# A change to a kernel

A Trainium2 kernel in raw Bass. Each change is traced through the code before it is run; then its result is given, and at the end why.

## The inputs

From the reference program:

~~~python
kernel_name = 'mk_adj_resnorm_d2_adj_r2_fd17ea'
_drawn_inputs = setup_inputs
def setup_inputs(seed: int=0):
    np.random.seed(seed)
    _w = jnp.asarray
    def _rec_inputs():
        import jax
        import jax.numpy as jnp
        _gk = jax.random.key(seed)
        x = -0.000125 + 0.9999 * jax.random.normal(jax.random.fold_in(_gk, 1), (8, 1024, 256), jnp.float32)
        _a = jax.random.bernoulli(jax.random.fold_in(_gk, 2), 0.00390625, (1024, 1024))
        _af = _a.astype(jnp.float32)
        adj = _af
        return (x, adj)
    x, adj = _rec_inputs()
    def _L0_gnn_setup():
        import jax, jax.numpy as jnp
        import numpy as np
        ALPHA = 0.2
        key = jax.random.key(seed)
        k0, k1, k2, k3 = jax.random.split(key, 4)
        B, N, C, F = (64, 512, 256, 256)
        x = jax.random.normal(k0, (B, N, C), dtype=jnp.float32)
        W = jax.random.normal(k1, (C, F), dtype=jnp.float32) * (1.414 / np.sqrt(C + F))
        a = jax.random.normal(k2, (2 * F, 1), dtype=jnp.float32) * (1.414 / np.sqrt(2 * F + 1))
        beta = jnp.ones((1,), dtype=jnp.float32)
        mask = (jax.random.uniform(k3, (N, N)) < 0.3).astype(jnp.float32)
        return {'x': x, 'W': W, 'a': a, 'beta': beta, 'mask': mask}
    _L0_gnn_all = _L0_gnn_setup()
    _L0_gnn_in = {k: v for k, v in _L0_gnn_all.items() if k in ('W', 'a', 'beta')}
    del _L0_gnn_all
    def _L1_gnn_setup():
        import jax, jax.numpy as jnp
        import numpy as np
        B, N, F_IN, F_OUT = (16, 1024, 256, 256)
        key = jax.random.key(seed)
        k1, k2, k3 = jax.random.split(key, 3)
        x = jax.random.normal(k1, (B, N, F_IN), dtype=jnp.float32)
        adj = jax.random.uniform(k2, (N, N), dtype=jnp.float32)
        bound = np.sqrt(6.0 / F_OUT)
        weight = jax.random.uniform(k3, (F_IN, F_OUT), dtype=jnp.float32, minval=-bound, maxval=bound)
        bias = jnp.zeros((F_OUT,), dtype=jnp.float32)
        return {'x': x, 'adj': adj, 'weight': weight, 'bias': bias}
    _L1_gnn_all = _L1_gnn_setup()
    _L1_gnn_in = {k: v for k, v in _L1_gnn_all.items() if k in ('weight', 'bias')}
    del _L1_gnn_all
    return {'x': x, 'adj': adj, 'L0_gnn_W': _L0_gnn_in['W'], 'L0_gnn_a': _L0_gnn_in['a'], 'L0_gnn_beta': _L0_gnn_in['beta'], 'L1_gnn_weight': _L1_gnn_in['weight'], 'L1_gnn_bias': _L1_gnn_in['bias']}
def setup_inputs(seed=0):
    import zlib
    import numpy as np
    out = dict(_drawn_inputs(seed))
    spreads = {'L1_gnn_bias': (0.0, 0.1)}
    factors = {'L0_gnn_a': 6.23}
    for name, (base, spread) in spreads.items():
        noise = np.random.default_rng([zlib.crc32(name.encode()), seed]).standard_normal(out[name].shape)
        drawn = base * np.exp(spread * noise) if base else spread * noise
        out[name] = jnp.asarray(drawn.astype(out[name].dtype))
    for name, factor in factors.items():
        out[name] = (out[name] * factor).astype(out[name].dtype)
    return out
~~~

## The kernel

This version passes the check below.

~~~python
from contextlib import ExitStack
import concourse.bass as bass
import concourse.mybir as mybir
F32 = mybir.dt.float32
F32R = mybir.dt.float32r
ALU = mybir.AluOpType
ACT = mybir.ActivationFunctionType
AXX = mybir.AxisListType.X
P = 128
B, N, D = 8, 1024, 256
T = N // P
C = D // P
NT = B * T
PAIRS = T // 2
HALF = T // 2 * P
SLOPE = 0.2
EPS = 1e-5
TINY = 1.2e-38
ZR = 2
SR = 2
XS = 2 * T
def build(nc, x, xT, adj, adjT, W0, a, beta, W1, bias, out):
    with ExitStack() as ctx:
        def sb(name, shape, dt=F32):
            return ctx.enter_context(nc.sbuf_tensor(name, shape, dt))
        def pb(name):
            return ctx.enter_context(nc.psum_tensor(name, [P, 512], F32))
        def sem(name):
            return ctx.enter_context(nc.semaphore(name))
        def rings(columns):
            return [columns[:, i, :] for i in range(columns.shape[1])]
        adj_sb = sb("adj_sb", [P, T, N])
        adjT_hi = sb("adjT_hi", [P, T, N], F32R)
        adjT_lo = sb("adjT_lo", [P, T, N], F32R)
        w0_hi = sb("w0_hi", [P, C, D], F32R)
        w0_lo = sb("w0_lo", [P, C, D], F32R)
        w1_hi = sb("w1_hi", [P, C, D], F32R)
        w1_lo = sb("w1_lo", [P, C, D], F32R)
        ident = sb("ident", [P, P])
        beta_ident = sb("beta_ident", [P, P])
        bias_bc = sb("bias_bc", [P, D])
        beta_bc = sb("beta_bc", [P, 1])
        deg = sb("deg", [P, T])
        deg_pos = sb("deg_pos", [P, T])
        dis = sb("dis", [P, T])
        neg_half = sb("neg_half", [P, T // 2])
        neg_one = sb("neg_one", [P, 2])
        ones = sb("ones", [P, 1])
        rest_sum = sb("rest_sum", [P, T])
        rest_any = sb("rest_any", [P, T])
        rest_max = sb("rest_max", [1, 1])
        need_rest = sb("need_rest", [1, 1], mybir.dt.int32)
        xT_sb = sb("xT_sb", [P, 2, C, 2 * P])
        xs_hi = sb("xs_hi", [P, C, 2 * P], F32R)
        xs_lo = sb("xs_lo", [P, C, 2 * P], F32R)
        h_hi = sb("h_hi", [P, 2, T, D], F32R)
        h_lo = sb("h_lo", [P, 2, T, D], F32R)
        s12 = sb("s12", [P, 2, T, 2])
        s2b = sb("s2b", [P, N])
        score = sb("score", [P, ZR, N])
        prob = sb("prob", [P, N])
        pt_hi = sb("pt_hi", [P, T, P], F32R)
        pt_lo = sb("pt_lo", [P, T, P], F32R)
        elu = sb("elu", [P, D])
        (row_max, neg_max, row_sum, inv_sum, var_eps, rstd, mean_rstd, shift) = rings(
            sb("per_row", [P, 8, SR]))
        o_var_eps, o_rstd, o_mean_rstd, o_shift = rings(sb("o_per_row", [P, 4, 2]))
        stats = sb("stats", [P, SR, 6])
        mv = sb("mv", [P, SR, 2])
        x1 = sb("x1", [P, XS, D])
        x1s_hi = sb("x1s_hi", [P, 2, D], F32R)
        x1s_lo = sb("x1s_lo", [P, 2, D], F32R)
        gt_hi = sb("gt_hi", [P, 2, C, HALF], F32R)
        gt_lo = sb("gt_lo", [P, 2, C, HALF], F32R)
        o_stats = sb("o_stats", [P, 2, 6])
        o_mv = sb("o_mv", [P, 2, 2])
        v12 = sb("v12", [P, C, 2])
        w0_raw = s2b[:, 0:C * D].rearrange("p (c d) -> p c d", c=C)
        a_bc = s2b[:, C * D:C * D + 2 * D]
        w1_raw = score[:, 1, 0:C * D].rearrange("p (c d) -> p c d", c=C)
        products = prob[:, :].rearrange("p (v d) -> p v d", v=2 * C)
        adjT_raw = [x1[:, T + 4 * k:T + 4 * k + 4, :].rearrange("p s d -> p (s d)") for k in range(2)]
        bank_pt = [pb("bank_pt0"), pb("bank_pt1")]
        bank_att = pb("bank_att")
        bank_mix = pb("bank_mix")
        bank_acc = [pb(f"bank_acc{i}") for i in range(4)]
        x_in = [sem(f"x_in{s}") for s in range(XS // 2)]
        out_done = [sem(f"out_done{s}") for s in range(XS // 2)]
        xT_in = [sem(f"xT_in{q}") for q in range(2)]
        adj_in = [sem(f"adj_in{t}") for t in range(T)]
        adjT_in = [sem(f"adjT_in{k}") for k in range(2)]
        w0_in, w1_in, bias_in, beta_in, a_in = (
            sem("w0_in"), sem("w1_in"), sem("bias_in"), sem("beta_in"), sem("a_in"))
        const_done = sem("const_done")
        v_done, w0_rounded, w1_rounded, w_split = sem("v_done"), sem("w0_rounded"), sem("w1_rounded"), sem("w_split")
        beta_done = sem("beta_done")
        adjT_rounded, adjT_split, adjT_checked = sem("adjT_rounded"), sem("adjT_split"), sem("adjT_checked")
        rest_any_done, rest_count_done, rest_max_done, need_rest_ready = (
            sem("rest_any_done"), sem("rest_count_done"), sem("rest_max_done"), sem("need_rest_ready"))
        deg_done, deg_clamped, deg_rooted, dis_ready = (
            sem("deg_done"), sem("deg_clamped"), sem("deg_rooted"), sem("dis_ready"))
        x_rounded, x_split = sem("x_rounded"), sem("x_split")
        h_done, h_rounded, h_split = sem("h_done"), sem("h_rounded"), sem("h_split")
        s_ready, s2row_done, s2b_ready = sem("s_ready"), sem("s2row_done"), sem("s2b_ready")
        z_ready, leaky_done, max_done, negmax_done = (
            sem("z_ready"), sem("leaky_done"), sem("max_done"), sem("negmax_done"))
        exp_done, prob_ready = sem("exp_done"), sem("prob_ready")
        pt_done, pt_rounded, pt_split = sem("pt_done"), sem("pt_rounded"), sem("pt_split")
        att_done, eu_done, em_done, elu_done = sem("att_done"), sem("eu_done"), sem("em_done"), sem("elu_done")
        r_done, stats_done, mv_done, ve_done = sem("r_done"), sem("stats_done"), sem("mv_done"), sem("ve_done")
        rstd_done, x1_ready, x1b_done = sem("rstd_done"), sem("x1_ready"), sem("x1b_done")
        mean_rstd_done, shift_done = sem("mean_rstd_done"), sem("shift_done")
        omean_rstd_done, oshift_done = sem("omean_rstd_done"), sem("oshift_done")
        x1s_done = sem("x1s_done")
        x1s_rounded, x1s_split, x1s_used = sem("x1s_rounded"), sem("x1s_split"), sem("x1s_used")
        gt_rounded, gt_split, product_done = sem("gt_rounded"), sem("gt_split"), sem("product_done")
        acc_done, r2_done, ostats_done, omv_done, ove_done, orstd_done, result_ready = (
            sem("acc_done"), sem("r2_done"), sem("ostats_done"), sem("omv_done"), sem("ove_done"),
            sem("orstd_done"), sem("result_ready"))
        def wait(eng, signal, count):
            if not isinstance(count, int) or count > 0:
                eng.wait_ge(signal, count)
        def live(b, t, shift=0):
            return not isinstance(b, int) or 0 <= T * b + t + shift < NT
        def batch_live(b):
            return not isinstance(b, int) or 0 <= b < B
        def steps(eng, step):
            for g in range(-T // 2, T):
                step(g // T, g // T // 2, g // T % 2, g % T)
            with eng.Fori(0, (B - 2) // 2) as i:
                for b, half, u in ((i * 2 + 1, i, 1), (i * 2 + 2, i + 1, 0)):
                    for t in range(T):
                        step(b, half, u, t)
            for b in (B - 1, B):
                for t in range(T):
                    step(b, b // 2, b % 2, t)
        def x0_part(buffer, q):
            return buffer[:, q // 2, :, q % 2 * 2 * P:(q % 2 + 1) * 2 * P]
        def deg_group(b, t):
            return {-1: 0, 2: 1}.get(T * b + t) if isinstance(b, int) else None
        def slot(u, t, shift=0):
            return (T * u + t + shift) % XS
        def adjT_step(b, t):
            k = T * b + t + 1 if isinstance(b, int) else -1
            return k if 0 <= k < T else None
        def deg_steps(b, t):
            g = T * b + t if isinstance(b, int) else T
            return (0, 1) if g == -T // 2 else (g + T // 2 + 1,) if -T // 2 < g < T // 2 - 1 else ()
        block = ctx.enter_context(nc.Block())
        @block.sync
        def _(sp):
            def load_xT(b, q):
                m = b * PAIRS + q
                wait(sp, h_done, m - 1)
                sp.dma_start(xT_sb[:, q % 2, :, :], xT[m]).then_inc(xT_in[q % 2], 16)
            def load_x(b, u, q):
                s = slot(u, 2 * q)
                sp.dma_start(x1[:, s:s + 2, :], x[b * PAIRS + q]).then_inc(x_in[s // 2], 16)
            def round_(b, half_before, u):
                for c, q in ((b + 1, 2), (b + 1, 3), (b + 2, 0), (b + 2, 1)):
                    if batch_live(c):
                        load_xT(c, q)
                for q in range(PAIRS):
                    s = slot(1 - u, 2 * q)
                    if batch_live(b - 1):
                        sp.wait_ge(result_ready, (b - 1) * PAIRS + q + 2)
                        sp.dma_start(out[(b - 1) * PAIRS + q], x1[:, s:s + 2, :]).then_inc(out_done[s // 2], 16)
                for q in range(PAIRS):
                    s = slot(1 - u, 2 * q)
                    if batch_live(b - 1) and batch_live(b + 1):
                        sp.wait_ge(out_done[s // 2], (half_before + 1) * 16)
                        load_x(b + 1, 1 - u, q)
            load_xT(0, 0)
            sp.dma_start(w0_raw, W0).then_inc(w0_in, 16)
            sp.dma_start(a_bc, a.to_broadcast([P, 2 * D])).then_inc(a_in, 16)
            load_xT(0, 1)
            sp.dma_start(beta_bc[:, :], beta.to_broadcast([P, 1])).then_inc(beta_in, 16)
            sp.dma_start(w1_raw, W1).then_inc(w1_in, 16)
            sp.dma_start(bias_bc[:, :], bias.to_broadcast([P, D])).then_inc(bias_in, 16)
            for t in range(1):
                sp.dma_start(adj_sb[:, t, :], adj[t]).then_inc(adj_in[t], 16)
            load_xT(0, 2)
            load_xT(0, 3)
            for t in range(1, T):
                sp.dma_start(adj_sb[:, t, :], adj[t]).then_inc(adj_in[t], 16)
            for k in range(2):
                sp.dma_start(adjT_raw[k], adjT[k]).then_inc(adjT_in[k], 16)
            load_x(0, 0, 0)
            load_xT(1, 0)
            load_xT(1, 1)
            for q in range(1, PAIRS):
                load_x(0, 0, q)
            for k in range(2, T):
                if k in (3, 4):
                    load_xT(1, k - 1)
                sp.wait_ge(adjT_checked, k - 1)
                sp.dma_start(adjT_raw[k % 2], adjT[k]).then_inc(adjT_in[k % 2], 16)
            sp.wait_ge(adjT_checked, T)
            for q in range(PAIRS):
                load_x(1, 1, q)
            load_xT(2, 0)
            load_xT(2, 1)
            with sp.Fori(0, (B - 4) // 2) as i:
                round_(i * 2 + 1, i, 1)
                round_(i * 2 + 2, i, 0)
            for b in range(B - 3, B + 1):
                round_(b, (b - 1) // 2, b % 2)
            for s in range(XS // 2):
                sp.wait_ge(out_done[s], 16 * (B // 2))
        @block.gpsimd
        def _(pool):
            pool.memset(neg_half[:, :], -0.5).then_inc(omean_rstd_done, 1)
            pool.memset(neg_one[:, :], -1.0).then_inc(result_ready, 1)
            pool.memset(ones[:, :], 1.0)
            pool.memset(ident[:, :], 0.0).then_inc(const_done, 1)
            pool.wait_ge(const_done, 1)
            pool.affine_select(out=ident[:, :], in_=ident[:, :], compare_op=ALU.not_equal, fill=1.0, base=0,
                               pattern=[[-1, P]], channel_multiplier=1).then_inc(const_done, 1)
            pool.wait_ge(const_done, 2)
            def rest_of_x(b, q):
                pool.wait_ge(x_rounded, b * PAIRS + q + 1)
                pool.tensor_tensor(xs_lo[:, :, :], xT_sb[:, q % 2, :, :], xs_hi[:, :, :].bitcast(F32),
                                   ALU.subtract).then_inc(x_split, 1)
            def step(b, half, u, t):
                n = b * T + t
                if batch_live(b + 1) and t < 4:
                    rest_of_x(b + 1, t)
                if live(b, t, -2):
                    k, s = (t - 2) % T, slot(u, t, -2)
                    wait(pool, x1s_used, n - 3)
                    if isinstance(b, int) and n in (2, 6):
                        pool.wait_ge(dis_ready, n // 4 + 1)
                    pool.wait_ge(x1_ready, n - 1)
                    if live(b, t, -1):
                        pool.wait_ge(r_done, n)
                    pool.tensor_tensor(elu[:, :], x1[:, s, :], dis[:, k:k + 1].to_broadcast([P, D]),
                                       ALU.mult).then_inc(x1s_done, 1)
                    pool.wait_ge(x1s_rounded, n - 1)
                    pool.wait_ge(x1s_done, n - 1)
                    pool.tensor_tensor(x1s_lo[:, t % 2, :], elu[:, :], x1s_hi[:, t % 2, :].bitcast(F32),
                                       ALU.subtract).then_inc(x1s_split, 1)
                if live(b, t, -1):
                    k = (t - 1) % SR
                    one = slice(k, k + 1)
                    pool.wait_ge(ve_done, n)
                    pool.tensor_tensor(rstd[:, one], var_eps[:, one], neg_half[:, 0:1], ALU.pow).then_inc(rstd_done, 1)
                    pool.wait_ge(rstd_done, n)
                    pool.tensor_tensor(mean_rstd[:, one], mv[:, k, 0:1], rstd[:, one],
                                       ALU.mult).then_inc(mean_rstd_done, 1)
                    pool.wait_ge(mean_rstd_done, n)
                    pool.tensor_tensor(shift[:, one], mean_rstd[:, one], neg_one[:, 0:1],
                                       ALU.mult).then_inc(shift_done, 1)
                if batch_live(b - 1) and t >= 4:
                    m = (b - 1) * PAIRS + t - 3
                    pool.wait_ge(result_ready, m)
                    pool.wait_ge(ove_done, m)
                    pool.tensor_tensor(o_rstd[:, :], o_var_eps[:, :], neg_half[:, 0:2], ALU.pow).then_inc(orstd_done, 1)
                    pool.wait_ge(orstd_done, m)
                    pool.tensor_tensor(o_mean_rstd[:, :], o_mv[:, :, 0], o_rstd[:, :],
                                       ALU.mult).then_inc(omean_rstd_done, 1)
                    pool.wait_ge(omean_rstd_done, m + 1)
                    pool.tensor_tensor(o_shift[:, :], o_mean_rstd[:, :], neg_one[:, :], ALU.mult).then_inc(oshift_done, 1)
                if live(b, t, -2):
                    s = slot(u, t, -2)
                    if isinstance(b, int) and n == 2:
                        pool.wait_ge(bias_in, 16)
                    pool.wait_ge(x1s_split, n - 1)
                    pool.tensor_tensor(x1[:, s, :], x1[:, s, :], bias_bc[:, :], ALU.add).then_inc(x1b_done, 1)
                if live(b, t, 2):
                    k = (t + 2) % SR
                    pool.wait_ge(max_done, n + 3)
                    pool.tensor_tensor(neg_max[:, k:k + 1], row_max[:, k:k + 1], neg_one[:, 0:1],
                                       ALU.mult).then_inc(negmax_done, 1)
                if live(b, t):
                    s = slot(u, t)
                    pool.wait_ge(x_in[s // 2], (half + 1) * 16)
                    pool.wait_ge(elu_done, n + 1)
                    pool.tensor_tensor(x1[:, s, :], x1[:, s, :], elu[:, :], ALU.add).then_inc(r_done, 1)
                i = deg_group(b, t)
                if i is not None:
                    cols = slice(4 * i, 4 * i + 4)
                    pool.wait_ge(deg_clamped, i + 1)
                    pool.tensor_tensor(dis[:, cols], deg[:, cols], neg_half[:, :], ALU.pow).then_inc(deg_rooted, 1)
            steps(pool, step)
        @block.scalar
        def _(act):
            act.wait_ge(w0_in, 16)
            nc.scalar.activation(w0_hi[:, :, :], w0_raw, ACT.Copy).then_inc(w0_rounded, 1)
            def round_h(b, par, q):
                act.wait_ge(h_done, b * PAIRS + q + 1)
                nc.scalar.activation(h_hi[:, par, 2 * q:2 * q + 2, :], bank_mix[:, :].rearrange(
                    "p (j d) -> p j d", j=2), ACT.Copy).then_inc(h_rounded, 1)
            def normalize_out(b, u, q):
                act.wait_ge(oshift_done, b * PAIRS + q + 1)
                for i in range(2):
                    s = slot(u, 2 * q + i)
                    last = nc.scalar.activation(x1[:, s, :], x1[:, s, :], ACT.Identity,
                                                scale=o_rstd[:, i:i + 1], bias=o_shift[:, i:i + 1])
                last.then_inc(result_ready, 1)
            def round_gt(b, i):
                if i == 0:
                    act.wait_ge(acc_done, b + 1)
                else:
                    act.wait_ge(x1s_used, b * T + T)
                for c in range(C):
                    nc.scalar.activation(gt_hi[:, i, c, :], bank_acc[2 * i + c][:, :], ACT.Copy).then_inc(gt_rounded, 1)
            def copy_s2(b, i):
                if i == 0:
                    wait(act, z_ready, b * T)
                act.wait_ge(s2row_done, b * 2 + i + 1)
                nc.scalar.activation(s2b[:, i * HALF:(i + 1) * HALF], bank_mix[:, :], ACT.Copy).then_inc(s2b_ready, 1)
            for q in range(PAIRS):
                act.wait_ge(h_done, q + 1)
                nc.scalar.activation(h_hi[:, 0, 2 * q:2 * q + 2, :], bank_acc[q][:, :].rearrange(
                    "p (j d) -> p j d", j=2), ACT.Copy).then_inc(h_rounded, 1)
            act.wait_ge(w1_in, 16)
            nc.scalar.activation(w1_hi[:, :, :], w1_raw, ACT.Copy).then_inc(w1_rounded, 1)
            def step(b, half, u, t):
                n = b * T + t
                if live(b, t, -2):
                    k, s = (t - 2) % T, slot(u, t, -2)
                    if isinstance(b, int) and n in (2, 6):
                        act.wait_ge(dis_ready, n // 4 + 1)
                    wait(act, x1s_used, n - 3)
                    act.wait_ge(x1_ready, n - 1)
                    nc.scalar.activation(x1s_hi[:, t % 2, :], x1[:, s, :], ACT.Copy,
                                         scale=dis[:, k:k + 1]).then_inc(x1s_rounded, 1)
                if batch_live(b - 1) and t == 2:
                    round_gt(b - 1, 0)
                if live(b, t, 1):
                    k = (t + 1) % SR
                    wait(act, pt_done, n * 2 + 2)
                    act.wait_ge(negmax_done, n + 2)
                    nc.scalar.activation(prob[:, :], score[:, k % ZR, :], ACT.Exp,
                                         bias=neg_max[:, k:k + 1],
                                         accum_out=row_sum[:, k:k + 1]).then_inc(exp_done, 1)
                if batch_live(b + 1) and t == 5:
                    copy_s2(b + 1, 0)
                if live(b, t):
                    act.wait_ge(att_done, n + 1)
                    wait(act, r_done, n)
                    if live(b, t, -2):
                        act.wait_ge(x1s_split, n - 1)
                    nc.scalar.activation(elu[:, :], bank_att[:, 0:D], ACT.Exp,
                                         scale=inv_sum[:, t % SR:t % SR + 1]).then_inc(eu_done, 1)
                if batch_live(b + 1) and t < 4:
                    round_h(b + 1, 1 - u, t)
                if batch_live(b + 1) and t == 5:
                    copy_s2(b + 1, 1)
                if live(b, t, 1):
                    for i in range(2):
                        act.wait_ge(pt_done, n * 2 + 3 + i)
                        nc.scalar.activation(pt_hi[:, 4 * i:4 * i + 4, :], bank_pt[i][:, :].rearrange(
                            "p (k q) -> p k q", k=4), ACT.Copy).then_inc(pt_rounded, 1)
                if live(b, t, -1):
                    k, s = (t - 1) % SR, slot(u, t, -1)
                    act.wait_ge(shift_done, n)
                    nc.scalar.activation(x1[:, s, :], x1[:, s, :], ACT.Identity, scale=rstd[:, k:k + 1],
                                         bias=shift[:, k:k + 1]).then_inc(x1_ready, 1)
                if batch_live(b - 1) and t >= 4:
                    normalize_out(b - 1, 1 - u, t - 4)
                if live(b, t, 3):
                    tz = (t + 3) % T
                    par = u if t + 3 < T else 1 - u
                    if tz == 0:
                        act.wait_ge(s2b_ready, b * 2 + 4)
                    if isinstance(b, int) and n == -2:
                        act.wait_ge(w_split, 2)
                    wait(act, exp_done, n + 2)
                    nc.scalar.activation(score[:, (t + 3) % ZR, :], s2b[:, :], ACT.Identity,
                                         bias=s12[:, par, tz, 0:1]).then_inc(z_ready, 1)
                if batch_live(b - 1) and t == 2:
                    round_gt(b - 1, 1)
                k = adjT_step(b, t)
                if k is not None:
                    act.wait_ge(adjT_split, k + 1)
                    nc.scalar.activation(adjT_raw[k % 2], adjT_lo[:, k, :].bitcast(F32), ACT.Abs,
                                         accum_out=rest_sum[:, k:k + 1]).then_inc(adjT_checked, 1)
            steps(act, step)
        @block.vector
        def _(dve):
            dve.memset(row_max[:, :], 0.0)
            dve.wait_ge(w0_in, 16)
            dve.wait_ge(a_in, 16)
            for c in range(C):
                for j in range(2):
                    last = dve.tensor_tensor_reduce(out=products[:, 2 * c + j, :], in0=w0_raw[:, c, :], in1=a_bc[:, j * D:(j + 1) * D],
                                                    scale=1.0, scalar=0.0, op0=ALU.mult, op1=ALU.add,
                                                    accum_out=v12[:, c, j:j + 1])
            last.then_inc(v_done, 1)
            dve.wait_ge(w0_rounded, 1)
            dve.tensor_tensor(w0_lo[:, :, :], w0_raw, w0_hi[:, :, :].bitcast(F32), ALU.subtract).then_inc(w_split, 1)
            def split_x(b, q):
                m = b * PAIRS + q
                dve.wait_ge(xT_in[q % 2], (b * 2 + q // 2 + 1) * 16)
                if isinstance(b, int) and b == 0:
                    dve.tensor_copy(x0_part(gt_hi, q), xT_sb[:, q % 2, :, :]).then_inc(x_rounded, 1)
                    dve.wait_ge(x_rounded, m + 1)
                    dve.tensor_tensor(x0_part(gt_lo, q), xT_sb[:, q % 2, :, :],
                                      x0_part(gt_hi, q).bitcast(F32), ALU.subtract).then_inc(x_split, 1)
                else:
                    dve.wait_ge(h_done, m)
                    dve.tensor_copy(xs_hi[:, :, :], xT_sb[:, q % 2, :, :]).then_inc(x_rounded, 1)
            def rest_of_h(b, par, q, bank):
                dve.wait_ge(h_rounded, b * PAIRS + q + 1)
                dve.tensor_tensor(h_lo[:, par, 2 * q:2 * q + 2, :], bank[:, :].rearrange("p (j d) -> p j d", j=2),
                                  h_hi[:, par, 2 * q:2 * q + 2, :].bitcast(F32), ALU.subtract).then_inc(h_split, 1)
            def rest_of_gt(b, i):
                for c in range(C):
                    dve.wait_ge(gt_rounded, b * 4 + 2 * i + c + 1)
                    dve.tensor_tensor(gt_lo[:, i, c, :], bank_acc[2 * i + c][:, :], gt_hi[:, i, c, :].bitcast(F32),
                                      ALU.subtract).then_inc(gt_split, 1)
            def residual(b, u, q):
                if q == 0:
                    dve.wait_ge(x1b_done, b * T + T)
                dve.wait_ge(product_done, b * PAIRS + q + 1)
                for j in range(2):
                    m = 2 * q + j
                    s = slot(u, m)
                    dve.scalar_tensor_tensor(out=x1[:, s, :], in0=bank_mix[:, j * D:(j + 1) * D],
                                             scalar=dis[:, m:m + 1], in1=x1[:, s, :], op0=ALU.mult,
                                             op1=ALU.add).then_inc(r2_done, 1)
            def step(b, half, u, t):
                n = b * T + t
                out_pair = batch_live(b - 1) and t >= 4
                if batch_live(b + 1) and t == 0:
                    split_x(b + 1, 0)
                if batch_live(b - 1) and t == 2:
                    rest_of_gt(b - 1, 0)
                if batch_live(b - 1) and t == 3:
                    rest_of_gt(b - 1, 1)
                if out_pair:
                    q = t - 4
                    residual(b - 1, 1 - u, q)
                    for i in range(2):
                        s = slot(1 - u, 2 * q + i)
                        dve.wait_ge(r2_done, b * T - T + 2 * q + i + 1)
                        dve.bn_stats(o_stats[:, i, :], x1[:, s, :]).then_inc(ostats_done, 1)
                    dve.wait_ge(omean_rstd_done, b * PAIRS - PAIRS + q + 1)
                    dve.wait_ge(ostats_done, b * T - T + 2 * q + 2)
                if live(b, t, -1):
                    dve.wait_ge(stats_done, n)
                if live(b, t, 2):
                    k = (t + 2) % ZR
                    dve.wait_ge(z_ready, n + 3)
                    dve.scalar_tensor_tensor(out=score[:, k, :], in0=score[:, k, :], scalar=SLOPE,
                                             in1=score[:, k, :], op0=ALU.mult, op1=ALU.max).then_inc(leaky_done, 1)
                if out_pair:
                    for i in range(2):
                        dve.bn_aggr(o_mv[:, i, :], o_stats[:, i, :]).then_inc(omv_done, 1)
                    dve.wait_ge(omv_done, b * T - T + 2 * q + 2)
                    dve.tensor_scalar(o_var_eps[:, :], o_mv[:, :, 1], EPS, None, ALU.add).then_inc(ove_done, 1)
                if live(b, t, -1):
                    k = (t - 1) % SR
                    dve.bn_aggr(mv[:, k, :], stats[:, k, :]).then_inc(mv_done, 1)
                    if live(b, t, 2):
                        dve.wait_ge(leaky_done, n + 3)
                    dve.wait_ge(mv_done, n)
                    dve.tensor_scalar(var_eps[:, k:k + 1], mv[:, k, 1:2], EPS, None, ALU.add).then_inc(ve_done, 1)
                if live(b, t, 1):
                    k, m = (t + 1) % SR, (t + 1) % T
                    dve.wait_ge(exp_done, n + 2)
                    dve.reciprocal(inv_sum[:, k:k + 1], row_sum[:, k:k + 1])
                    if isinstance(b, int) and n == -1:
                        dve.wait_ge(beta_done, 1)
                    dve.scalar_tensor_tensor(out=prob[:, m * P:(m + 1) * P], in0=beta_ident[:, :],
                                             scalar=row_sum[:, k:k + 1], in1=prob[:, m * P:(m + 1) * P],
                                             op0=ALU.mult, op1=ALU.add).then_inc(prob_ready, 1)
                if live(b, t, 2):
                    k = (t + 2) % SR
                    m = (t + 2) % T
                    if isinstance(b, int) and n + 2 < T:
                        dve.wait_ge(adj_in[m], 16)
                    if not live(b, t, -1):
                        dve.wait_ge(leaky_done, n + 3)
                    dve.tensor_tensor_reduce(out=score[:, k % ZR, :], in0=score[:, k % ZR, :], in1=adj_sb[:, m, :],
                                             scale=1.0, scalar=-3.4e38, op0=ALU.mult, op1=ALU.max,
                                             accum_out=row_max[:, k:k + 1]).then_inc(max_done, 1)
                if live(b, t):
                    dve.wait_ge(eu_done, n + 1)
                    dve.tensor_scalar(elu[:, :], elu[:, :], 1.0, -1.0,
                                      ALU.min, ALU.add).then_inc(em_done, 1)
                if batch_live(b + 1) and live(b, t) and t < 4:
                    dve.tensor_copy(s12[:, 1 - u, 2 * t:2 * t + 2, :],
                                    bank_att[:, D:D + 4].rearrange("p (j v) -> p j v", v=2)).then_inc(s_ready, 1)
                if live(b, t):
                    e = elu[:, :]
                    dve.wait_ge(em_done, n + 1)
                    dve.scalar_tensor_tensor(out=e, in0=bank_att[:, 0:D], scalar=inv_sum[:, t % SR:t % SR + 1],
                                             in1=e, op0=ALU.mult, op1=ALU.max).then_inc(elu_done, 1)
                if live(b, t, 1):
                    for i in range(2):
                        dve.wait_ge(pt_rounded, n * 2 + 3 + i)
                        dve.tensor_tensor(pt_lo[:, 4 * i:4 * i + 4, :], bank_pt[i][:, :].rearrange(
                            "p (k q) -> p k q", k=4), pt_hi[:, 4 * i:4 * i + 4, :].bitcast(F32),
                            ALU.subtract).then_inc(pt_split, 1)
                if batch_live(b + 1) and t < 4:
                    rest_of_h(b + 1, 1 - u, t, bank_mix)
                if batch_live(b + 1) and t < 3:
                    split_x(b + 1, t + 1)
                if live(b, t):
                    k = t % SR
                    dve.wait_ge(r_done, n + 1)
                    dve.bn_stats(stats[:, k, :], x1[:, slot(u, t), :]).then_inc(stats_done, 1)
                k = adjT_step(b, t)
                if k is not None:
                    dve.wait_ge(adjT_in[k % 2], 16 * (k // 2 + 1))
                    dve.tensor_copy(adjT_hi[:, k, :], adjT_raw[k % 2]).then_inc(adjT_rounded, 1)
                    dve.wait_ge(adjT_rounded, k + 1)
                    dve.tensor_tensor(adjT_lo[:, k, :], adjT_raw[k % 2], adjT_hi[:, k, :].bitcast(F32),
                                      ALU.subtract).then_inc(adjT_split, 1)
                for m in deg_steps(b, t):
                    dve.wait_ge(adj_in[m], 16)
                    dve.reduce_sum(deg[:, m:m + 1], adj_sb[:, m, :], AXX).then_inc(deg_done, 1)
                i = deg_group(b, t)
                if i is not None:
                    cols = slice(4 * i, 4 * i + 4)
                    dve.wait_ge(deg_done, 4 * i + 4)
                    dve.tensor_scalar(deg_pos[:, cols], deg[:, cols], 0.0, None, ALU.is_gt)
                    dve.tensor_scalar(deg[:, cols], deg[:, cols], TINY, None, ALU.max).then_inc(deg_clamped, 1)
                i = deg_group(b, t - 1)
                if i is not None:
                    cols = slice(4 * i, 4 * i + 4)
                    dve.wait_ge(deg_rooted, i + 1)
                    dve.tensor_tensor(dis[:, cols], dis[:, cols], deg_pos[:, cols], ALU.mult).then_inc(dis_ready, 1)
                if isinstance(b, int) and T * b + t == T - 1:
                    dve.wait_ge(adjT_checked, T)
                    dve.tensor_scalar(rest_any[:, :], rest_sum[:, :], 0.0, None, ALU.not_equal).then_inc(rest_any_done, 1)
                    dve.wait_ge(rest_count_done, 1)
                    dve.reduce_max(rest_max[:, :], bank_mix[0:1, 0:T], AXX).then_inc(rest_max_done, 1)
                    dve.wait_ge(rest_max_done, 1)
                    dve.tensor_scalar(need_rest[:, :], rest_max[:, :], 0.0, None, ALU.is_gt).then_inc(need_rest_ready, 1)
            for q in range(PAIRS):
                split_x(0, q)
                if q:
                    rest_of_h(0, 0, q - 1, bank_acc[q - 1])
            dve.wait_ge(h_done, PAIRS)
            dve.tensor_copy(s12[:, 0, :, :], bank_mix[:, 0:2 * T].rearrange("p (j v) -> p j v", v=2)).then_inc(s_ready, PAIRS)
            rest_of_h(0, 0, PAIRS - 1, bank_acc[PAIRS - 1])
            dve.wait_ge(w1_rounded, 1)
            dve.tensor_tensor(w1_lo[:, :, :], w1_raw, w1_hi[:, :, :].bitcast(F32), ALU.subtract).then_inc(w_split, 1)
            dve.wait_ge(const_done, 2)
            dve.wait_ge(beta_in, 16)
            dve.tensor_scalar(beta_ident[:, :], ident[:, :], beta_bc[:, :], None, ALU.mult).then_inc(beta_done, 1)
            steps(dve, step)
        @block.tensor
        def _(pe):
            def product(bank, lhs, rhs, pieces, first=True, last=True, skip=False):
                passes = [(l, r, p) for p in pieces for l, r in ((0, 0), (0, 1), (1, 0))]
                for j, (l, r, p) in enumerate(passes):
                    mm = pe.matmul(bank, lhs[l](p), rhs[r](p), start=first and j == 0,
                                   stop=last and j == len(passes) - 1, skip_group_check=skip)
                return mm
            def make_s(b, q, bank, at, first):
                pe.wait_ge(xT_in[q % 2], (b * 2 + q // 2 + 1) * 16)
                for j in range(2):
                    for c in range(C):
                        pe.matmul(bank[:, at + 2 * j:at + 2 * j + 2], xT_sb[:, q % 2, c, j * P:(j + 1) * P],
                                  v12[:, c, :], start=first and c == 0, stop=c == C - 1,
                                  skip_group_check=not first)
            def make_h(b, q, parts, bank):
                pe.wait_ge(x_split, b * PAIRS + q + 1)
                for j in range(2):
                    cols = slice(j * P, (j + 1) * P)
                    x_parts = [lambda c, s=s: s[:, c, cols] for s in parts]
                    mm = product(bank[:, j * D:(j + 1) * D], x_parts,
                                 [lambda c, w=w: w[:, c, :] for w in (w0_hi, w0_lo)], range(C))
                mm.then_inc(h_done, 1)
            def s2_rows(b, par, i):
                if i == 0:
                    pe.wait_ge(s_ready, b * PAIRS + PAIRS)
                for j in range(4):
                    mm = pe.transpose(bank_mix[:, j * P:(j + 1) * P],
                                      s12[:, par, 4 * i + j, 1:2].to_broadcast([P, P]), ident[:, :])
                mm.then_inc(s2row_done, 1)
            def attend(u, i):
                return product(bank_att[:, 0:D], [lambda k, p=p: p[:, k, :] for p in (pt_hi, pt_lo)],
                               [lambda k, h=h: h[:, u, k, 0:D] for h in (h_hi, h_lo)],
                               range(4 * i, 4 * i + 4), first=i == 0, last=i == 1)
            def accumulate(par, k, i, need_rest_value):
                def one_pass(l, r, first=False, last=False):
                    for c in range(C):
                        mm = pe.matmul(bank_acc[2 * i + c][:, :], l[:, par, c * P:(c + 1) * P],
                                       r[:, k, i * HALF:(i + 1) * HALF], start=first and k == 0,
                                       stop=last and k == T - 1)
                    return mm
                one_pass(x1s_hi, adjT_hi, first=True)
                if need_rest_value is None:
                    one_pass(x1s_hi, adjT_lo)
                else:
                    with pe.If(need_rest_value != 0):
                        one_pass(x1s_hi, adjT_lo)
                mm = one_pass(x1s_lo, adjT_hi, last=True)
                return mm
            def times_w1(q):
                for j in range(2):
                    cols = slice((q % 2 * 2 + j) * P, (q % 2 * 2 + j + 1) * P)
                    mm = product(bank_mix[:, j * D:(j + 1) * D],
                                 [lambda c, g=g: g[:, q // 2, c, cols] for g in (gt_hi, gt_lo)],
                                 [lambda c, w=w: w[:, c, :] for w in (w1_hi, w1_lo)], range(C))
                mm.then_inc(product_done, 1)
            pe.wait_ge(v_done, 1)
            for q in range(PAIRS):
                make_s(0, q, bank_mix, 4 * q, True)
                if q == 0:
                    pe.wait_ge(w_split, 1)
                make_h(0, q, [x0_part(g, q) for g in (gt_hi, gt_lo)], bank_acc[q])
            pe.wait_ge(const_done, 2)
            loaded = []
            def rest_flag(b):
                return None if isinstance(b, int) and b < 1 else loaded[0]
            def step(b, half, u, t):
                n = b * T + t
                if live(b, t):
                    if t == 0:
                        pe.wait_ge(h_split, b * PAIRS + PAIRS)
                    wait(pe, elu_done, n)
                    pe.wait_ge(pt_split, n * 2 + 1)
                    attend(u, 0)
                    if batch_live(b + 1) and t < 4:
                        make_s(b + 1, t, bank_att, D, False)
                if batch_live(b + 1) and t == 5:
                    if isinstance(b, int) and b == 0:
                        pe.wait_ge(h_split, 2 * PAIRS)
                    wait(pe, r2_done, b * T - T + 4)
                    s2_rows(b + 1, 1 - u, 0)
                if live(b, t):
                    pe.wait_ge(pt_split, n * 2 + 2)
                    attend(u, 1).then_inc(att_done, 1)
                if batch_live(b + 1) and t < 4:
                    if t > 0:
                        pe.wait_ge(h_split, b * PAIRS + PAIRS + t)
                    make_h(b + 1, t, [xs_hi, xs_lo], bank_mix)
                if batch_live(b + 1) and t == 5:
                    pe.wait_ge(s2b_ready, b * 2 + 3)
                    s2_rows(b + 1, 1 - u, 1)
                if live(b, t, 1):
                    pe.wait_ge(prob_ready, n + 2)
                    for i in range(2):
                        for j in range(4):
                            k = 4 * i + j
                            mm = pe.transpose(bank_pt[i][:, j * P:(j + 1) * P], prob[:, k * P:(k + 1) * P],
                                              ident[:, :])
                        mm.then_inc(pt_done, 1)
                if live(b, t, -3):
                    k = (t - 3) % T
                    if k == 0:
                        wait(pe, gt_split, b * 4)
                    accumulate((t - 1) % 2, k, 1, rest_flag(b)).then_inc(x1s_used, 1)
                if live(b, t, -2):
                    k = (t - 2) % T
                    if isinstance(b, int) and n - 2 < T:
                        pe.wait_ge(adjT_split, k + 1)
                    if k == 0:
                        wait(pe, gt_split, b * 4 - 2)
                    pe.wait_ge(x1s_split, n - 1)
                    mm = accumulate(t % 2, k, 0, rest_flag(b))
                    if k == T - 1:
                        mm.then_inc(acc_done, 1)
                if batch_live(b - 1) and 3 <= t < 7:
                    q = t - 3
                    if batch_live(b + 1) and t == 3:
                        pe.wait_ge(h_split, b * PAIRS + 2 * PAIRS)
                    elif batch_live(b + 1) and t == 5:
                        pe.wait_ge(s2b_ready, b * 2 + 4)
                    elif t > 3:
                        pe.wait_ge(r2_done, b * T - T + 2 * q)
                    if q % 2 == 0:
                        pe.wait_ge(gt_split, b * 4 - 2 + q)
                    times_w1(q)
                if isinstance(b, int) and n == T - 1:
                    pe.wait_ge(rest_any_done, 1)
                    pe.wait_ge(s2b_ready, 4)
                    pe.matmul(bank_mix[0:1, 0:T], ones[:, :], rest_any[:, :], start=True,
                              stop=True).then_inc(rest_count_done, 1)
                    pe.wait_ge(need_rest_ready, 1)
                    loaded.append(pe.value_load(need_rest[0:1, 0:1], min_val=0, max_val=1))
            steps(pe, step)
def kernel(x, adj, L0_gnn_W, L0_gnn_a, L0_gnn_beta, L1_gnn_weight, L1_gnn_bias):
    import numpy as np
    import concourse.bacc as bacc
    from concourse.bass_utils import run_bass_kernel_spmd
    x = np.asarray(x)
    adj = np.asarray(adj)
    pairs = B * PAIRS
    arrays = {
        "x_d": x.reshape(pairs, 2, P, D).transpose(0, 2, 1, 3),
        "xT_d": x.reshape(pairs, 2 * P, C, P).transpose(0, 3, 2, 1),
        "adj_d": adj.reshape(T, P, N),
        "adjT_d": adj.T.reshape(T, P, N),
        "W0_d": np.asarray(L0_gnn_W).reshape(C, P, D).transpose(1, 0, 2),
        "a_d": np.asarray(L0_gnn_a).reshape(1, 2 * D),
        "beta_d": np.asarray(L0_gnn_beta).reshape(1, 1),
        "W1_d": np.asarray(L1_gnn_weight).reshape(C, P, D).transpose(1, 0, 2),
        "bias_d": np.asarray(L1_gnn_bias).reshape(1, D),
    }
    arrays = {name: np.ascontiguousarray(v) for name, v in arrays.items()}
    nc = bacc.Bacc("TRN2", target_bir_lowering=False, num_devices=1)
    args = [nc.dram_tensor(name, v.shape, mybir.dt.from_np(v.dtype), kind="ExternalInput").ap()
            for name, v in arrays.items()]
    out = nc.dram_tensor("out_d", (pairs, P, 2, D), F32, kind="ExternalOutput").ap()
    build(nc, *args, out)
    result = run_bass_kernel_spmd(nc, [arrays], core_ids=[0]).results[0]["out_d"]
    return np.ascontiguousarray(result.transpose(0, 2, 1, 3)).reshape(B, N, D)
~~~

## The check

Each version is built for the chip and then run in the instruction-level simulator with its race detector on. The run must end, and the outputs must be finite and agree with the reference within bounds. A version can fail by a data race, a semaphore race, a deadlock, NaN or inf, wrong values, a read of memory that it has not written, or a refusal by the build. The simulator fills memory that was never written with NaN and refuses most reads of bytes that still belong to an earlier tile.

## Change 1, to the kernel above

~~~diff
--- before.py
+++ after.py
@@ -62,8 +62,8 @@
         pt_hi = sb("pt_hi", [P, T, P], F32R)
         pt_lo = sb("pt_lo", [P, T, P], F32R)
         elu = sb("elu", [P, D])
-        (row_max, neg_max, row_sum, inv_sum, var_eps, rstd, mean_rstd, shift) = rings(
-            sb("per_row", [P, 8, SR]))
+        (neg_inv, row_max, neg_max, row_sum, inv_sum, var_eps, rstd, mean_rstd, shift) = rings(
+            sb("per_row", [P, 9, SR]))
         o_var_eps, o_rstd, o_mean_rstd, o_shift = rings(sb("o_per_row", [P, 4, 2]))
         stats = sb("stats", [P, SR, 6])
         mv = sb("mv", [P, SR, 2])
@@ -104,7 +104,7 @@
         s_ready, s2row_done, s2b_ready = sem("s_ready"), sem("s2row_done"), sem("s2b_ready")
         z_ready, leaky_done, max_done, negmax_done = (
             sem("z_ready"), sem("leaky_done"), sem("max_done"), sem("negmax_done"))
-        exp_done, prob_ready = sem("exp_done"), sem("prob_ready")
+        exp_done, inv_done, prob_ready = sem("exp_done"), sem("inv_done"), sem("prob_ready")
         pt_done, pt_rounded, pt_split = sem("pt_done"), sem("pt_rounded"), sem("pt_split")
         att_done, eu_done, em_done, elu_done = sem("att_done"), sem("eu_done"), sem("em_done"), sem("elu_done")
         r_done, stats_done, mv_done, ve_done = sem("r_done"), sem("stats_done"), sem("mv_done"), sem("ve_done")
@@ -275,7 +275,7 @@
                     s = slot(u, t)
                     pool.wait_ge(x_in[s // 2], (half + 1) * 16)
                     pool.wait_ge(elu_done, n + 1)
-                    pool.tensor_tensor(x1[:, s, :], x1[:, s, :], elu[:, :], ALU.add).then_inc(r_done, 1)
+                    pool.tensor_tensor(x1[:, s, :], x1[:, s, :], elu[:, :], ALU.subtract).then_inc(r_done, 1)
                 i = deg_group(b, t)
                 if i is not None:
                     cols = slice(4 * i, 4 * i + 4)
@@ -343,6 +343,9 @@
                         act.wait_ge(x1s_split, n - 1)
                     nc.scalar.activation(elu[:, :], bank_att[:, 0:D], ACT.Exp,
                                          scale=inv_sum[:, t % SR:t % SR + 1]).then_inc(eu_done, 1)
+                    act.wait_ge(eu_done, n + 1)
+                    nc.scalar.activation(elu[:, :], elu[:, :], ACT.Relu, scale=-1.0,
+                                         bias=ones[:, :]).then_inc(em_done, 1)
                 if batch_live(b + 1) and t < 4:
                     round_h(b + 1, 1 - u, t)
                 if batch_live(b + 1) and t == 5:
@@ -460,12 +463,14 @@
                 if live(b, t, 1):
                     k, m = (t + 1) % SR, (t + 1) % T
                     dve.wait_ge(exp_done, n + 2)
-                    dve.reciprocal(inv_sum[:, k:k + 1], row_sum[:, k:k + 1])
+                    dve.reciprocal(inv_sum[:, k:k + 1], row_sum[:, k:k + 1]).then_inc(inv_done, 1)
                     if isinstance(b, int) and n == -1:
                         dve.wait_ge(beta_done, 1)
                     dve.scalar_tensor_tensor(out=prob[:, m * P:(m + 1) * P], in0=beta_ident[:, :],
                                              scalar=row_sum[:, k:k + 1], in1=prob[:, m * P:(m + 1) * P],
                                              op0=ALU.mult, op1=ALU.add).then_inc(prob_ready, 1)
+                    dve.wait_ge(inv_done, n + 2)
+                    dve.tensor_scalar(neg_inv[:, k:k + 1], inv_sum[:, k:k + 1], -1.0, None, ALU.mult)
                 if live(b, t, 2):
                     k = (t + 2) % SR
                     m = (t + 2) % T
@@ -476,18 +481,14 @@
                     dve.tensor_tensor_reduce(out=score[:, k % ZR, :], in0=score[:, k % ZR, :], in1=adj_sb[:, m, :],
                                              scale=1.0, scalar=-3.4e38, op0=ALU.mult, op1=ALU.max,
                                              accum_out=row_max[:, k:k + 1]).then_inc(max_done, 1)
-                if live(b, t):
-                    dve.wait_ge(eu_done, n + 1)
-                    dve.tensor_scalar(elu[:, :], elu[:, :], 1.0, -1.0,
-                                      ALU.min, ALU.add).then_inc(em_done, 1)
                 if batch_live(b + 1) and live(b, t) and t < 4:
                     dve.tensor_copy(s12[:, 1 - u, 2 * t:2 * t + 2, :],
                                     bank_att[:, D:D + 4].rearrange("p (j v) -> p j v", v=2)).then_inc(s_ready, 1)
                 if live(b, t):
                     e = elu[:, :]
                     dve.wait_ge(em_done, n + 1)
-                    dve.scalar_tensor_tensor(out=e, in0=bank_att[:, 0:D], scalar=inv_sum[:, t % SR:t % SR + 1],
-                                             in1=e, op0=ALU.mult, op1=ALU.max).then_inc(elu_done, 1)
+                    dve.scalar_tensor_tensor(out=e, in0=bank_att[:, 0:D], scalar=neg_inv[:, t % SR:t % SR + 1],
+                                             in1=e, op0=ALU.mult, op1=ALU.min).then_inc(elu_done, 1)
                 if live(b, t, 1):
                     for i in range(2):
                         dve.wait_ge(pt_rounded, n * 2 + 3 + i)
~~~

### Trace

1. The hunks, in order.
 - `per_row` grows from `[P, 8, SR]` to `[P, 9, SR]`, with a new first ring `neg_inv`.
 - New semaphore `inv_done`.
 - Pool's residual op changes from `ALU.add` to `ALU.subtract` on `x1`, `elu`.
 - ACT gains a wait on `eu_done` and a Relu on `elu` with scale -1.0 and bias `ones`, incrementing `em_done`.
 - DVE's reciprocal increments `inv_done`; after the `prob` op come a wait on it and a `tensor_scalar` into `neg_inv`.
 - The DVE block with `wait_ge(eu_done, n + 1)` and the min/add on `elu` is removed.
 - The last ELU op takes `neg_inv` and `ALU.min`.

2. Space and rings. `per_row` goes from 64 to 72 bytes per partition, which is small. `rings` yields nine slices for nine names, so each name has its own two columns. `dve.memset(row_max[:, :], 0.0)` follows the name, so it still clears the right ring.

3. Arithmetic. With z = att * inv, ACT writes e = exp(z), then relu(1 - e) = -min(e - 1, 0). DVE computes min(-z, relu(1 - e)) = -max(z, min(e - 1, 0)) = -elu(z). For z = 2: min(-2, 0) = -2. For z = -1: min(1, 0.632) = 0.632, which is -elu(-1). An overflowing exp gives relu(-inf) = 0. Pool's subtract then gives x + elu. The signs agree, and Pool is still the only reader of `elu` in this use.

4. Is `ones` written before ACT reads it? Pool does `pool.memset(ones[:, :], 1.0)` without an increment, before the `ident` memset and every `negmax_done` increment. At n = -1 ACT waits `negmax_done` >= 1, and the first Relu is at n = 0. Each Pool core works through its instructions in order, so a complete later Pool instruction implies the memset is complete on every core. The shape [P, 1] is a legal bias. This closes.

5. `elu` on ACT. Exp increments `eu_done` to n + 1; `act.wait_ge(eu_done, n + 1)` precedes the Relu, so the read after write on the same engine has a semaphore between. n = 0 waits 1, n = 30 waits 31, n = 63 waits 64. Only this Exp increments `eu_done`. DVE's later in-place op waits `em_done` n + 1, now incremented only by the Relu, once per live step: 1, 31, 64. The Exp still waits `r_done` and `x1s_split`, so Pool's earlier uses of `elu` are over.

6. `inv_done` and `neg_inv`. Reciprocals run from n = -1 to n = 62. The waits are n + 2 = 1 at the first, 64 at the last, and match the count. Is `neg_inv` visible to its reader one step later? DVE's `pt_split` increments of step n come after that write in the queue. PE waits them before `attend` at n + 1, which leads to `att_done`, then ACT's Exp and Relu, then `dve.wait_ge(em_done, n + 2)` before the read. For row 63, the write at n = 62 goes through `pt_split` 127 and 128 to `em_done` 64. The reuse of slot k two rows later follows the old reads, since `dve.wait_ge(inv_done, n + 2)` just before the write waits for a reciprocal that comes after those reads in the queue. This closes.

7. The removed block took `dve.wait_ge(eu_done, n + 1)` with it. Directly after it stands, unchanged:
 `dve.tensor_copy(s12[:, 1 - u, 2 * t:2 * t + 2, :], bank_att[:, D:D + 4]...)` under `t < 4`.
 The new wait, `dve.wait_ge(em_done, n + 1)`, stands after this copy. The bytes copied are written by PE's `make_s(b + 1, t, bank_att, D, False)` in the same step, between `attend(u, 0)` and `attend(u, 1)`. Before the change, `eu_done` n + 1 implied `att_done` n + 1, hence both the columns and the end of the bank's matmuls. Does another wait on DVE give the same?

8. Test at n = 0 (b = 0, t = 0). The earlier DVE waits of this step are:
 - `xT_in` and `h_done` 4 from `split_x(1, 0)`: `h_done` 4 comes from the PE prologue.
 - `z_ready` 3: given by ACT at n = -1. ACT's `z_ready` increment of step 0 would be number 4.
 - `exp_done` 2: ACT's Exp at n = 0 stands before `act.wait_ge(att_done, n + 1)` and needs only `pt_done` 2 and `negmax_done` 2.
 - `leaky_done` 3 and `adj_in`: DVE itself and a DMA.
 None needs PE's step-0 `make_s` or `attend`. DVE can reach the copy while PE is still in the 12 matmuls of `attend(u, 0)` or in `make_s`, or has not begun them.

9. Test at a middle trip, b = 3, t = 2, n = 26. `rest_of_gt(2, 0)` waits `gt_rounded`, which ACT does before its wait on `att_done` 27. `stats_done` 26, `mv_done` 26 and `exp_done` 28 belong to earlier rows or to work ahead of that wait. `z_ready` 29 was done by ACT at n = 25, after `att_done` 26 only. At t = 3, `rest_of_gt(2, 1)` waits on values that ACT rounded at the end of its t = 2 step, after `att_done` 27, while PE's row n = 27 is needed. So no order arises here either. The last such trip, b = 6, t = 3, n = 51, has the same waits with `att_done` 52 uncovered.

10. Does PE wait for DVE's copy instead? Before step-n `make_s`, PE waits `elu_done` n and `pt_split` 2n + 1, both from DVE's step n - 1. Nothing on PE's side in step n waits for DVE's `s_ready` of that step until `s2_rows` at t = 5. The write by PE and the read by DVE are therefore unordered in both directions, on the same bytes and also on one bank in which `attend` writes columns 0 to 255. The Trainium skill's PSUM page says that a TensorE write and a VectorE read of one bank and quadrant at once raise a collision, even on disjoint columns.

11. Consequences for later data. If the read came early at n = 0, it would be a read of memory that the kernel has not written, which the check refuses; on a chip `s12` could take old values, giving wrong scores. That depends on timing; PE may well be ahead of DVE's 1024-wide passes. The missing order exists on every schedule.

12. Weighing. The sign algebra, `neg_inv`, `ones` and the new counts all close. The `s12` copy from `bank_att` lost its only ordering with PE, already at n = 0. The race detector is expected to report this pair first; unwritten data or wrong values are only possible, and there is no cycle of waits or illegal operand in sight.

Verdict before the run: it fails with a data race (chance of passing: 4 in 100).

### Result

The version failed with a data race.

~~~text
PsumBankConflict: PSUM bank conflict (core 0): DVE READ(bank_att) and the earlier PE WRITE(bank_att) both use PSUM bank 2, partitions 0-31, and nothing orders them: the earlier instruction is PE instruction #108 and engine DVE is only synchronized with PE instructions through #80.
Prior Instruction I-3809 :  PE Matmult out=[dt.float32@bank_att_set:[[512, 128], [1, 256]]] in=[dt.float32r@h_hi_set+1792:[[4096, 128], [1, 256]], dt.float32r@pt_lo_set+896:[[1024, 128], [1, 128]]] start_tensor_calc=False stop_tensor_calc=True tile_size=(128, 128) tile_position=(0, 0)  update:S[att_done]++1
Current Instruction I-2412 : DVE TensorCopy out=[dt.float32@s12_set+16:[[32, 128], [1, 4]]] in=[dt.float32@bank_att_set+256:[[512, 128], [1, 4]]]  update:S[s_ready]++1
~~~

## Trying a fix

Steps 7, 8 and 10 found this. `s12_set+16` fits the t = 0 copy, `bank_att_set+256` its column D, and PE #108 is `attend`'s last matmul (k = 7). Waiting on `eu_done` restores PE's order and keeps ACT's Exp read of `bank_att` apart, which `att_done` would not.

~~~diff
--- before.py
+++ after.py
@@ -483,4 +483,5 @@
                                              accum_out=row_max[:, k:k + 1]).then_inc(max_done, 1)
                 if batch_live(b + 1) and live(b, t) and t < 4:
+                    dve.wait_ge(eu_done, n + 1)
                     dve.tensor_copy(s12[:, 1 - u, 2 * t:2 * t + 2, :],
                                     bank_att[:, D:D + 4].rearrange("p (j v) -> p j v", v=2)).then_inc(s_ready, 1)
~~~

`eu_done` n + 1 follows `att_done` n + 1, so PE's matmuls and ACT's Exp have left the bank before the copy, while the Relu touches only SBUF. Counts run 1 at n = 0 to 52 at n = 51, one Exp each, and no cycle arises because the later `em_done` wait already needs that Exp. The remaining risk is a hidden fault over `ones`, `neg_inv` or the Relu; their orders and signs close in the trace. Chance of passing: 93 in 100.

The patched version passed the check.

The run confirms that the added `dve.wait_ge(eu_done, n + 1)` orders the `s12` copy after PE's matmuls and that the counts close; the patched version was not run on a chip. The patch cures the fault. It gives up only an overlap of the copy with `attend` and the Exp, which the shared bank forbids anyway. The Relu, `neg_inv` and subtract stay, and the printed code shows no second place to mend.

## Why change 1 failed

In the passing kernel `dve.wait_ge(eu_done, n + 1)` stood before the copy. ACT's Exp waits `att_done` n + 1 before it increments `eu_done`, so that one wait covered `make_s`, all of `attend` and the Exp's own read of the bank.

The rule comes from the message and from the Trainium skill's PSUM page: a TensorE write and a VectorE read of one bank and quadrant must not overlap, even on disjoint columns. If they overlap a chip raises `PSUM_COLLISION` and reads mostly come back wrong; a copy that runs before `make_s` also takes whatever those columns held before.

The trace in hindsight. Steps 7 to 10 decided it and hold. The list of waits in step 8 leaves out `inv_done` 2, which DVE's own reciprocal gives, so it orders nothing against PE's step. Step 7 asked which operation besides the ELU relied on the removed wait; steps 8 to 10 showed that neither DVE's earlier waits nor PE's own waits order the copy against this step's matmuls. Recounted: `attend(u, 0)` has 4 × 3 = 12 matmuls, DVE waits `z_ready` 3 at n = 0 and ACT gave it at n = -1, and at n = 26 the needed 29 came at n = 25. The patched version keeps `neg_inv`, the Relu with `ones` and the subtract, so its pass supports the closures in steps 3 to 6 as far as the check reaches.

To carry over. When a change moves an operation to another engine and takes its wait along, check every later instruction on the old engine up to a wait that gives the same order again, above all a PSUM read that relied on the wait without naming it, even where its columns differ from those being written.
